# Normalised cross-attention followed by a top-1 routed expert feed-forward layer

A Trainium2 kernel in raw Bass, and a series of changes to it. Each change is traced through the code, then its result is given.

The kernel works on 8192 tokens as 64 tiles of 128 rows: groups of four tiles are normalised by DVE, then transposed and projected to Q by PE, which projects the context in `CT` to K and V; ScalarE copies the results out of PSUM. A second loop forms scores per tile, and DVE and ScalarE turn them into softmax exponentials in three rotating slots of `SB`, while Pool masks V and PE applies the output projection. Every eight tiles form a routing batch: DVE picks one of eight experts per token and computes a row, and Pool scatters token rows into the DRAM buffer `rows`. SP then loads blocks of 128 routed rows into the ring `RT`, the engines run the expert's two matmuls, and Pool's `home` scatters the result to `out`. Each hand-over between engines or DMAs is a named semaphore with a count, for instance per group, tile, batch, block or ring turn.

## The inputs

The reference program's inputs, by name, type and shape:

~~~text
x: float32 [128, 64, 128]
ctx_1024: float32 [128, 64, 128]
L0_xattn_Wq: float32 [128, 128]
L0_xattn_bq: float32 [128]
L0_xattn_Wk: float32 [128, 128]
L0_xattn_bk: float32 [128]
L0_xattn_Wv: float32 [128, 128]
L0_xattn_bv: float32 [128]
L0_xattn_Wo: float32 [128, 128]
L0_xattn_bo: float32 [128]
L0_ffn_Wr: float32 [8, 128]
L0_ffn_br: float32 [8]
L0_ffn_W1: float32 [8, 512, 128]
L0_ffn_b1: float32 [8, 512]
L0_ffn_W2: float32 [8, 128, 512]
L0_ffn_b2: float32 [8, 128]
~~~

## The kernel

This version passes the check below. Parts that the changes do not touch are left out, as marked.

~~~python
import concourse.bass as bass
from concourse import mybir
from contextlib import ExitStack
import numpy as np
P = 128
D = 128
SEQ = 64
BATCH = 128
TOK = BATCH * SEQ
NT = TOK // P
GT = 4
NG = NT // GT
GW = GT * P
H = 16
DK = D // H
HP = H // 2
E = 8
F = 512
FC = F // P
CAP = TOK + P
NB = TOK // P + E - 1
PADS = NB - TOK // P
ROWS = E * CAP + PADS * P
ST = 8
NS = NT // ST
RR = 8
ID, MU, RS = D, D + 1, D + 2
RW = D + 4
WEW = F + FC + D
EPS = 1e-5
SCALE = float(1.0 / np.sqrt(np.float32(DK)))
C_ID, C_TRI, C_ONE, C_OWN, C_DEN, C_SEL, C_PREF, C_BASE, C_LIM, C_BLK, C_EPS, C_1H, C_LE, C_END = np.cumsum(
    [0, P, P, P, 2 * DK, GT * 64, GT * P, E, E, NT, NB, 1, ST, E * E]).tolist()
(W_Q, W_K, W_V, W_BQ, W_BK, W_O, W_BV, W_BO, W_R, W_BR, W_END) = np.cumsum(
    [0, D, D, D, 1, 1, D, P, D, E, E]).tolist()
def constants():
    c = np.zeros((P, C_END), np.float32)
    p = np.arange(P)
    c[:, C_ID:C_ID + P] = np.eye(P)
    c[:, C_TRI:C_TRI + P] = p[:, None] < p[None, :]
    c[:, C_ONE:C_ONE + P] = 1
    for r in range(2):
        half = slice(SEQ * r, SEQ * r + SEQ)
        c[half, C_OWN + DK * r:C_OWN + DK * (r + 1)] = 1
        for t in range(GT):
            for z in range(2):
                c[half, C_DEN + 64 * t + 32 * z + 16 * z + DK * r + t:C_DEN + 64 * t + 32 * z + 16 * z + DK * (r + 1):GT] = 1
    for t in range(GT):
        c[:, C_SEL + P * t:C_SEL + P * (t + 1)] = (p[:, None] // DK == p[None, :] // DK) & (p[:, None] % DK == t)
    c[:, C_PREF:C_PREF + E] = E - np.arange(E)
    c[:, C_BASE:C_BASE + E] = CAP * np.arange(E)
    c[:, C_LIM:C_LIM + NT] = P * np.arange(NT)
    c[:, C_BLK:C_BLK + NB] = np.arange(NB)
    c[:, C_EPS] = EPS
    c[:, C_1H:C_1H + ST] = 1.5
    c[:, C_LE:C_LE + E * E] = (np.arange(E)[:, None] >= np.arange(E)[None, :]).reshape(-1)
    pad = np.zeros((P, RW), np.float32)
    pad[:, ID] = np.full(P, TOK, np.int32).view(np.float32)
    ids = np.ascontiguousarray(np.arange(TOK, dtype=np.int32).reshape(NT, P).T)
    return c, pad, ids
L_RD = 7
L_MUL = 8
L_X1 = 9
M_BN = L_X1 + 1
M_MOM = M_BN + ST - 1
M_SEED = 18
M_INV = (19, 20)
M_TR = L_X1 + 2
M_LG = M_TR + 1
M_TOP = 21
M_HOT = 22
M_RANK = 22
M_POS = 23
M_OUT = 23
INV_STEPS = 12
RK = 2 * P + 2 * ST * E
JS = 6
SOON = 2
STEPS = NT - ST + M_OUT - SOON + ST // 2
LAST = NT - ST + M_POS - SOON
# ... lines 81 to 83 left out
class Step:
# ... lines 85 to 87 left out
    def back(self, k):
        q, r = divmod(self.r - k, self.ring)
        return Step(self.it + q if q else self.it, r, self.ring)
    def turn(self, k):
        return self.it * (self.ring // k) + self.r // k + 1
    def batch(self, m):
# ... lines 94 to 96 left out
        return None if isinstance(j, int) and not 0 <= j < NS else j
    def routing(self, m):
        j = self.batch(m)
        if j is not None and j < JS:
            return j
        j = self.batch(m - SOON)
        return j if j is not None and j >= JS else None
def need(eng, sem, value):
    if not isinstance(value, int) or value > 0:
        eng.wait_ge(sem, value)
def steps(eng, first, last, ring, body, peel=0, tail=0):
    lo = -(-max(first, peel) // ring)
    hi = (last - tail) // ring
    for n in range(first, lo * ring):
        body(Step(n // ring, n % ring, ring))
    if hi - lo > 1:
        with eng.Fori(lo, hi) as it:
            for r in range(ring):
                body(Step(it, r, ring))
    else:
        hi = lo
    for n in range(hi * ring, last):
        body(Step(n // ring, n % ring, ring))
# ... lines 120 to 122 left out
def build(nc, x, ctxT, wts, we, w2, con, pad, ids, out):
    f32, i32 = mybir.dt.float32, mybir.dt.int32
    ALU, ACT, AX = mybir.AluOpType, mybir.ActivationFunctionType, mybir.AxisListType
    x_v = x.rearrange("(t p) d -> p t d", p=P)
    rows = nc.dram_tensor("rows", (ROWS, RW), f32).ap()
    ctx = ExitStack()
    with ctx:
        def sb(name, *shape, dt=f32):
            return ctx.enter_context(nc.sbuf_tensor(name, list(shape), dt))
        def sem(name):
            return ctx.enter_context(nc.semaphore(name))
        def sems(name, n):
            return [sem(f"{name}{i}") for i in range(n)]
        X = sb("X", P, NT, RW)
        BIG = sb("BIG", P, 3 * TOK)
        QT = BIG[:, 0:TOK]
        KT = BIG[:, TOK:2 * TOK]
        V = BIG[:, 2 * TOK:3 * TOK]
        C = sb("C", P, C_END)
        ident = C[:, C_ID:C_ID + P]
        W = sb("W", P, W_END)
        WQ, WK, WV, WO, BV = (W[:, a:a + D] for a in (W_Q, W_K, W_V, W_O, W_BV))
        BO = W[:, W_BO:W_BO + D]
        BQK = W[:, W_BQ:W_BQ + 2]
        WR, BR = W[:, W_R:W_R + E], W[:, W_BR:W_BR + E]
# ... lines 148 to 150 left out
        HALF, Y, YY = sb("HALF", P, ST), sb("Y", P, ST), sb("YY", P, ST)
        SD2 = sb("SD2", P, ST)
        LG, PREF = sb("LG", P, ST, E), sb("PREF", P, ST, E)
        TOP = sb("TOP", P, ST)
        HOT = sb("HOT", P, ST + 1, E, dt=mybir.dt.bfloat16)
        COUNT = sb("COUNT", P, 2, P, dt=mybir.dt.bfloat16)
        BASE = sb("BASE", P, E)
        BASE1 = sb("BASE1", 1, E)
        NB2 = NB - NB1
        CMP = W[0:1, W_Q:W_Q + E * max(NB1, NB2)]
        TB = W[0:1, W_BV:W_BV + 2 * NB2].rearrange("p (a n) -> p a n", a=2)
        TE = C[0:1, C_TRI:C_TRI + 10 * E].rearrange("p (a e) -> p a e", a=10)
        TI = C[0:1, C_ONE:C_ONE + 2 * E].rearrange("p (a e) -> p a e", a=2).bitcast(i32)
        TABI = sb("TABI", 1, 2, 2, NB, dt=i32)
        DONE = sb("DONE", 1, E + 1)
        POS = sb("POS", P, ST + 1, E)
        DEST = sb("DEST", P, ST)
        STAT, MS = sb("STAT", P, GT, 6), sb("MS", P, 4, GT)
        MV = sb("MV", P, 2, 2, GT)
        SD, RSTD = sb("SD", P, 2, GT), sb("RSTD", P, GT)
        KM = sb("KM", P, 2, HP, GW)
        SB = sb("SB", P, 3, H * SEQ)
        MX = sb("MX", P, 2, H)
        PT = sb("PT", P, 2, HP, P)
        XN = SB[:].rearrange("p r (t d) -> p (r t) d", d=D)[:, 0:2 * GT, :].rearrange("p (r t) d -> p r t d", r=2)
        XNT = SB[:, 1, :].rearrange("p (r w) -> p r w", r=2)
        CT = PT[:].rearrange("p r (k a) d -> p (r k) (a d)", k=2)
        VP = sb("VP", P, 2, 2, HP, 32)
        NUM = sb("NUM", P, 8, P)
        RD = sb("RD", P, 2, P)
        OT = sb("OT", P, 2, P)
# ... lines 182 to 192 left out
        assert at <= 2 * TOK
        at = 0
        RT, at = big(at, RR, RW)
        RN, at = big(at, 4, P)
        XT, at = big(at, 2, P)
        km = KM[:].rearrange("p r h k -> p (r h k)")
        W2 = km[:, 0:E * F].rearrange("p (e c d) -> p e c d", e=E, c=FC)
        WS = km[:, E * F:E * F + 4 * WEW].rearrange("p (r f) -> p r f", r=4)
        HT = SB[:, 0, :].rearrange("p (r f) -> p r f", r=2)
        YO = SB[:, 1, :].rearrange("p (r d) -> p r d", r=RR)
        assert at <= TOK
        IDS = sb("IDS", P, NT, dt=i32)
        DESTI = sb("DESTI", P, ST, dt=i32)
        CNTI = sb("CNTI", 1, E, dt=i32)
        PS = ctx.enter_context(nc.psum_tensor("PS", [P, 8 * 512], f32))
        def bank(k, n=1):
            return PS[:, 512 * k:512 * (k + n)]
        con_in, w_in, ids_in, w2_in = sem("con_in"), sem("w_in"), sem("ids_in"), sem("w2_in")
        x_in, ct_in = sems("x_in", 4), sems("ct_in", 4)
        stat_done, mv_done, sd_done, rstd_done, xn_done = (sem(n) for n in ("stat_done", "mv_done", "sd_done", "rstd_done", "xn_done"))
        xt_done, xnt_ready = sem("xt_done"), sem("xnt_ready")
        q_done, k_done, v_done = sem("q_done"), sem("k_done"), sem("v_done")
# ... lines 215 to 224 left out
        stat2, mv2, inv_step, scaled = (sem(n) for n in ("stat2", "mv2", "inv_step", "scaled"))
        num_kept, rdx_done, wr_mm, wr_ready = (sem(n) for n in ("num_kept", "rdx_done", "wr_mm", "wr_ready"))
        seed_step, sd2_done, inv2_done = sem("seed_step"), sem("sd2_done"), sem("inv2_done")
        id_done, xt2_done, x1t_ready = (sem(n) for n in ("id_done", "xt2_done", "x1t_ready"))
        lgp_done, lg_ready, top_done, eq_done, pref_done, best_done, hot_done = (
            sem(n) for n in ("lgp_done", "lg_ready", "top_done", "eq_done", "pref_done", "best_done", "hot_done"))
        rank_done, zero_row, pos_done, posm_done, dest_done, desti_done = (
            sem(n) for n in ("rank_done", "zero_row", "pos_done", "posm_done", "dest_done", "desti_done"))
        base_carry = sem("base_carry")
        routed, sent = sems("routed", 4), sem("sent")
        padr_in, pads_out = sem("padr_in"), sem("pads_out")
        cnt_ready, tab_step, tab_ready, early = sem("cnt_ready"), sem("tab_step"), sem("tab_ready"), sem("early")
        rt_in, ws_ready, y_out = sems("rt_in", RR), sem("ws_ready"), sems("y_out", RR)
        we_in, rn_done = sem("we_in"), sem("rn_done")
        bx_done, bxt_ready, h_done, hb_done, h_ready = (sem(n) for n in ("bx_done", "bxt_ready", "h_done", "hb_done", "h_ready"))
        y_done, yx_done, yo_ready = sem("y_done"), sem("yx_done"), sem("yo_ready")
        block = ctx.enter_context(nc.Block())
        @block.sync
        def _(sp):
            def load_group(s):
                def go(before):
                    if before:
                        sp.wait_ge(stat_done, s.n - 3)
                    sp.dma_start(X[:, bass.ds(s.n * GT, GT), 0:D], x_v[:, bass.ds(s.n * GT, GT), :]).then_inc(x_in[s.r], 16)
                    if isinstance(s.n, int) and s.n == 0:
                        sp.dma_start(C[:], con).then_inc(con_in, 16)
                        sp.dma_start(W[:], wts).then_inc(w_in, 16)
                        sp.dma_start(IDS[:], ids).then_inc(ids_in, 16)
                    if before:
                        sp.wait_ge(v_done, s.n - 3)
                        sp.wait_ge(k_done, s.n - 3)
                    sp.dma_start(CT[:, s.r, :], ctxT[:, bass.ds(s.n * GW, GW)]).then_inc(ct_in[s.r], 16)
                go(not isinstance(s.n, int) or s.n >= 4)
            steps(sp, 0, NG, 4, load_group, peel=4)
            sp.wait_ge(zeroed, 8)
            def spread(s):
                sp.wait_ge(q_kept, s.n + 1)
                sp.sem_inc(spread_go, 1)
                need(sp, s_done, GT * (s.n - 1))
                sp.sem_inc(spread_go, 1)
                at = bass.ds(s.n * GW, GW)
                for g in range(2):
                    for j in range(HP):
                        own = slice(SEQ * g + DK * j, SEQ * g + DK * (j + 1))
                        sp.dma_start(KM[own, s.r, j, :], KT[own, at]).then_inc(km_in[s.r], 16)
            steps(sp, 1, NG, 2, spread, peel=2)
            for r in range(2):
                sp.wait_ge(km_in[r], 16 * H * (NG // 2 - 1 + r))
            sp.dma_start(PADR[:], pad).then_inc(padr_in, 16)
            sp.dma_start(WE[:], we).then_inc(we_in, 16)
            sp.wait_ge(s_done, NT - GT)
            sp.dma_start(W2, w2).then_inc(w2_in, 16)
            sp.wait_ge(padr_in, 16)
            for k in range(PADS):
                sp.dma_start(rows[E * CAP + k * P:E * CAP + (k + 1) * P, :], PADR[:]).then_inc(pads_out, 16)
            def load_block(part):
                def load(s):
                    whole = not isinstance(s.n, int)
                    if whole or s.n < NB:
                        row = sp.value_load(TABI[0:1, part, 0, bass.ds(s.n, 1)], min_val=0, max_val=ROWS - P)
                        need(sp, y_out[s.r], 16 * s.it)
                        sp.dma_start(RT[:, s.r, :], rows[bass.ds(row, P), :]).then_inc(rt_in[s.r], 16)
                return load
            sp.wait_ge(tab_ready, 1)
            sp.wait_ge(s_done, NT)
            for q in range(4):
                sp.wait_ge(routed[q], 16 * ST // 4 * (J1 + 1))
            steps(sp, 0, 3 * RR, RR, load_block(0), peel=RR)
            sp.wait_ge(cnt_ready, 1)
            for e in range(E):
                load_block(0)(Step(3, e, RR))
                end = sp.value_load(CNTI[0:1, e:e + 1], min_val=0, max_val=ROWS - P)
                sp.dma_start(rows[bass.ds(end, P), :], PADR[:]).then_inc(pads_out, 16)
            sp.wait_ge(tab_ready, 2)
            sp.wait_ge(pads_out, 16 * (PADS + E))
            for q in range(4):
                sp.wait_ge(routed[q], 16 * NT // 4)
            steps(sp, NB1, NB, RR, load_block(1), peel=NB1 + RR)
        @block.gpsimd
        def _(pool):
            pool.wait_ge(ids_in, 16)
            nc.gpsimd.tensor_copy(X[:, :, ID:ID + 1].bitcast(i32), IDS[:].unsqueeze(2)).then_inc(id_done, 1)
            nc.gpsimd.memset(X[:, :, RS + 1:RW], 0.0).then_inc(id_done, 1)
            pool.wait_ge(bo_ready, 1)
            clear = KM[:].rearrange("p r h k -> p (r h k)").rearrange("p (c w) -> p c w", c=8)
            def stage1(n):
                pool.wait_ge(xn_done, n + 1)
                g = X[:, n * GT:(n + 1) * GT, 0:D]
                nc.gpsimd.tensor_tensor(g, g, BO.unsqueeze(1).to_broadcast([P, GT, D]), ALU.add).then_inc(xb_done, 1)
                if n < 8:
                    nc.gpsimd.memset(clear[:, n, :], 0.0).then_inc(zeroed, 1)
                if n == 8:
                    nc.gpsimd.memset(VP[:], 0.0).then_inc(vp_clear, 1)
                    pool.wait_ge(zeroed, 4)
                    pool.wait_ge(k_kept, 1)
                if 8 <= n < 12:
                    for k in range(4 * (n - 8), 4 * (n - 7)):
                        g, j = divmod(k, HP)
                        own = slice(SEQ * g + DK * j, SEQ * g + DK * (j + 1))
                        pool.dma_start(KM[own, 0, j, :], KT[own, 0:GW]).then_inc(km_first, 16)
            for n in range(NG):
                stage1(n)
            pool.wait_ge(v_kept, NG)
            pool.wait_ge(vp_clear, 1)
            pool.wait_ge(id_done, 2)
            last_row, last_token = pool.to_reg(ROWS - 1), pool.to_reg(TOK - 1)
            def newton(j, first, last):
                for k in range(first, last):
# ... lines 333 to 342 left out
                    op.then_inc(inv_step, 1)
                    pool.wait_ge(inv_step, INV_STEPS * j + k + 1)
            def masks(s):
                j = s.batch(M_INV[0])
                if j is not None and j < JS:
                    pool.wait_ge(seed_step, 4 * j + 4)
                    newton(j, 0, 6)
                j = s.batch(M_INV[1])
                if j is not None and j < JS:
                    newton(j, 6, INV_STEPS)
                t = s.n - 1
                if 0 <= t < NT:
                    need(pool, od_done, t - 1)
                    for z in range(2):
                        dst = VP[:, t % 2].rearrange("p b (c z) m -> p (b c) z m", z=2)[:, :, z, 16 * z:16 * z + 16].rearrange("p g (r w) -> p g r w", w=DK)
                        v = V[:, bass.ds(t * P, P)].rearrange("p (g z w) -> p g z w", z=2, w=DK)[:, :, z, :].unsqueeze(2).to_broadcast([P, 8, 2, DK])
                        own = C[:, C_OWN:C_OWN + 2 * DK].rearrange("p (r w) -> p r w", w=DK).unsqueeze(1).to_broadcast([P, 8, 2, DK])
                        last = nc.gpsimd.tensor_tensor(dst, v, own, ALU.mult)
                    last.then_inc(vp_done, 1)
                j = s.routing(M_OUT)
                if j is not None:
                    pool.wait_ge(dest_done, j + 1)
                    for q in range(4):
                        need(pool, routed[q], 16 * (ST // 4) * j)
                    pool.sem_inc(sent, 1)
                    nc.gpsimd.tensor_copy(DESTI[:], DEST[:]).then_inc(desti_done, 1)
                    pool.wait_ge(desti_done, j + 1)
                    pool.sem_inc(sent, 1)
                for t in range(ST):
                    j = s.routing(M_OUT + t // 2)
                    if j is not None:
                        pool.sem_inc(sent, 1)
                        nc.gpsimd.indirect_dma_start(
                            out=rows, out_offset=bass.IndirectOffsetOnAxis(ap=DESTI[:, t:t + 1], axis=0),
                            in_=X[:, j * ST + t, :], in_offset=None,
                            bounds_check=last_row, oob_is_err=False).then_inc(routed[t % 4], 16)
            def home(s):
                pool.wait_ge(yo_ready, s.n + 1)
                pool.sem_inc(sent, 1)
                nc.gpsimd.indirect_dma_start(
                    out=out, out_offset=bass.IndirectOffsetOnAxis(ap=RT[:, s.r, ID:ID + 1].bitcast(i32), axis=0),
                    in_=YO[:, s.r, :], in_offset=None, bounds_check=last_token, oob_is_err=False).then_inc(y_out[s.r], 16)
            for n in range(STEPS):
                masks(Step(n // ST, n % ST, ST))
                if n >= F0 + 3:
                    k = n - F0 - 3
                    home(Step(k // RR, k % RR, RR))
            steps(pool, STEPS - F0 - 3, NB, RR, home)
            for r in range(RR):
                pool.wait_ge(y_out[r], 16 * len(range(r, NB, RR)))
        @block.scalar
        def _(act):
            act.wait_ge(warm, 1)
            nc.scalar.activation(MX[:, 0, 0:1], MX[:, 1, 0:1], ACT.Sqrt)
            act.wait_ge(con_in, 16)
            def root(n, dst, src, slots, mv, sd, rstd):
                need(act, rstd, n + 1 - slots)
                act.wait_ge(mv, n + 1)
                nc.scalar.activation(dst, src, ACT.Sqrt, bias=C[:, C_EPS:C_EPS + 1]).then_inc(sd, 1)
            def keep(t):
                whole = not isinstance(t.n, int)
                if whole or t.n < NG:
                    root(t.n, SD[:, t.r, :], MV[:, t.r, 1, :], 2, mv_done, sd_done, rstd_done)
                if not whole and t.n == NG - 1:
                    nc.scalar.activation(MX[:, 0, 0:1], MX[:, 1, 0:1], ACT.Exp)
                if not whole and t.n < 1:
                    return
                s = t.back(1)
                act.wait_ge(xt_done, s.n + 1)
                need(act, q_done, s.n - 1)
                nc.scalar.copy(XNT[:, s.r, :], bank(s.r)).then_inc(xnt_ready, 1)
                if isinstance(s.n, int) and s.n == 0:
                    act.wait_ge(w_in, 16)
                act.wait_ge(k_done, s.n + 1)
                nc.scalar.activation(KT[:, bass.ds(s.n * GW, GW)], bank(4 + s.r), ACT.Identity, bias=BQK[:, 1:2]).then_inc(k_kept, 1)
                act.wait_ge(v_done, s.n + 1)
                nc.scalar.copy(V[:, bass.ds(s.n * GW, GW)], bank(6 + s.r)).then_inc(v_kept, 1)
                act.wait_ge(q_done, s.n + 1)
                nc.scalar.activation(QT[:, bass.ds(s.n * GW, GW)], bank(2 + s.r), ACT.Identity, bias=BQK[:, 0:1]).then_inc(q_kept, 1)
            steps(act, 0, NG + 1, 2, keep, peel=4, tail=2)
            def softmax(s):
                n = s.n
                if 4 <= n < NT + 4:
                    act.wait_ge(od_done, n - 3)
                    need(act, ot_ready, n - 11)
                    nc.scalar.copy(NUM[:, (n - 4) % 8, :], bank(6)[:, P * (n % 2):P * (n % 2) + P]).then_inc(num_kept, 1)
                if 2 <= n < NT + 2:
                    act.wait_ge(pt_done, 2 * (n - 2) + 1)
                    nc.scalar.copy(PT[:, n % 2, 0:4, :].rearrange("p a b -> p (a b)"), bank(4)).then_inc(pt_ready, 1)
                for i in range(4):
                    j = s.batch(M_TR + 2 * i)
                    if j is not None:
                        act.wait_ge(xt2_done, 4 * j + i + 1)
                        need(act, lgp_done, 4 * j - 3 + i)
                        nc.scalar.copy(X1T[:, i].rearrange("p t d -> p (t d)"), bank(6)[:, 2 * P:4 * P]).then_inc(x1t_ready, 1)
                if 2 <= n < NT + 2:
                    act.wait_ge(pt_done, 2 * (n - 2) + 2)
                    nc.scalar.copy(PT[:, n % 2, 4:8, :].rearrange("p a b -> p (a b)"), bank(4)).then_inc(pt_ready, 1)
                j = s.batch(M_SEED)
                if j is not None and j >= JS:
                    act.wait_ge(mv2, j + 1)
                    need(act, inv2_done, j - JS)
                    nc.scalar.activation(SD2[:], VAR2[:], ACT.Sqrt, bias=C[:, C_EPS:C_EPS + 1]).then_inc(sd2_done, 1)
                if n < NT:
                    act.wait_ge(sub_done, n + 1)
                    nc.scalar.activation(SB[:, n % 3, :], SB[:, n % 3, :], ACT.Exp, scale=SCALE).then_inc(exp_done, 1)
            def ffn(part):
                def stage(s):
                    whole = not isinstance(s.n, int)
                    if whole or 1 <= s.n < NB + 1:
                        b = s.back(1)
                        act.wait_ge(bx_done, b.n + 1)
                        need(act, h_done, b.n - 1)
                        nc.scalar.copy(XT[:, b.r % 2, :], bank(b.r % 2)[:, 0:P]).then_inc(bxt_ready, 1)
                    if whole or s.n < NB:
                        need(act, h_done, s.n - 3)
                        need(act, yx_done, s.n - 3)
                        ex = act.value_load(TABI[0:1, part, 1, bass.ds(s.n, 1)], min_val=0, max_val=E - 1)
                        nc.scalar.copy(WS[:, s.r % 4, :], WE[:, bass.ds(ex, 1), :].rearrange("p e f -> p (e f)")).then_inc(ws_ready, 1)
                    if whole or s.n >= 2:
                        b = s.back(2)
                        act.wait_ge(hb_done, b.n + 1)
                        nc.scalar.activation(HT[:, b.r % 2, :], HT[:, b.r % 2, :], ACT.Relu).then_inc(h_ready, 1)
                return stage
# ... lines 467 to 479 left out
        def _(dve):
# ... lines 481 to 497 left out
            def normalise(dst, src, mean, inv):
                return nc.vector.tensor_scalar(dst, src, mean, inv, ALU.subtract, ALU.mult)
            nc.vector.memset(MX[:, 1, 0:1], 1.0).then_inc(warm, 1)
            def stage1(s):
                whole = not isinstance(s.n, int)
                if whole or s.n < NG:
                    dve.wait_ge(x_in[s.r], 16 * (s.it + 1))
                    xg = X[:, bass.ds(s.n * GT, GT), 0:D]
                    need(dve, half_done, s.n)
                    for t in range(GT):
                        last = nc.vector.bn_stats(STAT[:, t, :], xg[:, t, :])
                    last.then_inc(stat_done, 1)
                    dve.wait_ge(stat_done, s.n + 1)
                    need(dve, xn_done, s.n - 1)
                    moments(s.n, STAT, MS, MV[:, s.r % 2, 0, :], MV[:, s.r % 2, 1, :], half_done, gap_done, mv_done, (sd_done, s.n - 1))
                if whole or 1 <= s.n < NG + 1:
                    b = s.back(1)
                    need(dve, xt_done, b.n - 1)
                    xb = X[:, bass.ds(b.n * GT, GT), 0:D]
                    inverse(b.n, RSTD[:], SD[:, b.r % 2, :], sd_done, rstd_done, xn_done)
                    for t in range(GT):
                        last = normalise(XN[:, b.r % 2, t, :], xb[:, t, :], MV[:, b.r % 2, 0, t:t + 1], RSTD[:, t:t + 1])
                    last.then_inc(xn_done, 1)
                if not whole and s.n == 1:
                    dve.wait_ge(w_in, 16)
                    dve.wait_ge(bo_mm, 1)
                    dve.wait_ge(wr_mm, 1)
                    nc.vector.tensor_tensor(BO, bank(7)[:, 0:D], BO, ALU.add).then_inc(bo_ready, 1)
                    nc.vector.scalar_tensor_tensor(WR, bank(7)[:, D:D + E], -1.0 / D, WR, ALU.mult, ALU.add).then_inc(wr_ready, 1)
            steps(dve, 0, NG + 1, 4, stage1, peel=4, tail=1)
            nc.vector.memset(HOT[:, ST, :], 0.0).then_inc(zero_row, 1)
            nc.vector.tensor_copy(COUNT[:].rearrange("p a b -> p (a b)"), C[:, C_TRI:C_TRI + 2 * P]).then_inc(zero_row, 1)
            nc.vector.tensor_copy(BASE[:], C[:, C_BASE:C_BASE + E]).then_inc(base_carry, 1)
            def stage3_early(s):
                j = s.routing(M_TOP)
                if j is not None:
# ... lines 534 to 542 left out
                    nc.vector.tensor_tensor(PREF[:], bank(7)[:, 2 * P + ST * E * (j % 2):2 * P + ST * E * (j % 2 + 1)].rearrange("p (t e) -> p t e", e=E),
                                            X[:, bass.ds(j * ST, ST), RS:RS + 1].to_broadcast([P, ST, E]), ALU.mult).then_inc(scaled, 1)
                    dve.wait_ge(scaled, j + 1)
                    nc.vector.tensor_tensor(LG[:], PREF[:], BR.unsqueeze(1).to_broadcast([P, ST, E]), ALU.add).then_inc(lg_ready, 1)
                    dve.wait_ge(lg_ready, j + 1)
                    nc.vector.tensor_reduce(TOP[:], LG[:], axis=AX.X, op=ALU.max).then_inc(top_done, 1)
                    dve.wait_ge(top_done, j + 1)
                    nc.vector.tensor_tensor(PREF[:], LG[:], TOP[:].unsqueeze(2).to_broadcast([P, ST, E]), ALU.is_ge).then_inc(eq_done, 1)
                j = s.routing(M_HOT)
                if j is not None:
                    dve.wait_ge(eq_done, j + 1)
                    nc.vector.tensor_tensor(LG[:], PREF[:], C[:, C_PREF:C_PREF + E].unsqueeze(1).to_broadcast([P, ST, E]), ALU.mult).then_inc(pref_done, 1)
                    dve.wait_ge(pref_done, j + 1)
                    nc.vector.tensor_reduce(TOP[:], LG[:], axis=AX.X, op=ALU.max).then_inc(best_done, 1)
                    dve.wait_ge(best_done, j + 1)
                    need(dve, rank_done, j)
# ... lines 559 to 561 left out
                if j is not None:
# ... lines 563 to 574 left out
                    need(dve, desti_done, j)
                    nc.vector.tensor_reduce(DEST[:], LG[:], axis=AX.X, op=ALU.add).then_inc(dest_done, 1)
            def stage2(s):
                n = s.n
                stage3_early(s)
                sc = bank(2 * (n % 2), 2).rearrange("p (h k) -> p h k", h=H)
                if n < NT:
                    dve.wait_ge(s_done, n + 1)
                    nc.vector.tensor_reduce(MX[:, n % 2, :], sc, axis=AX.X, op=ALU.max).then_inc(mx_done, 1)
                g, late = divmod(n - L_RD, GT)
                if late == 0 and 0 <= g < NG:
                    dve.wait_ge(od_done, GT * g + GT)
                    nc.vector.reciprocal(RD[:, g % 2, :], bank(5)[:, P * (g % 2):P * (g % 2) + P]).then_inc(rd_done, 1)
                if n < NT:
# ... lines 589 to 609 left out
            def stage3_late(s):
# ... lines 611 to 622 left out
                if j is not None and j < JS:
                    dve.wait_ge(mv2, j + 1)
                    nc.vector.tensor_scalar(VAR2[:], VAR2[:], EPS, None, ALU.add).then_inc(seed_step, 1)
                    dve.wait_ge(seed_step, 4 * j + 1)
                    nc.vector.tensor_scalar(YY[:].bitcast(i32), VAR2[:].bitcast(i32), 1, None, ALU.logical_shift_right).then_inc(seed_step, 1)
                    dve.wait_ge(seed_step, 4 * j + 2)
                    nc.vector.tensor_scalar(Y[:].bitcast(i32), YY[:].bitcast(i32), -1.0, float(0x5f3759df), ALU.mult, ALU.add).then_inc(seed_step, 1)
                    dve.wait_ge(seed_step, 4 * j + 3)
                    nc.vector.tensor_scalar(HALF[:], VAR2[:], 0.5, None, ALU.mult).then_inc(seed_step, 1)
                    dve.wait_ge(seed_step, 4 * j + 4)
            made = [0]
            def link(ins):
                made[0] += 1
                ins.then_inc(tab_step, 1)
                dve.wait_ge(tab_step, made[0])
            def row(k):
                return TE[0:1, k, :]
# ... lines 640 to 643 left out
            def blocks_of(dst, base, more):
                link(nc.vector.scalar_tensor_tensor(TI[:, 0, :], base, more, first, ALU.add, ALU.subtract))
                link(nc.vector.tensor_scalar(TI[:, 1, :], TI[:, 0, :], 7, None, ALU.logical_shift_right))
                link(nc.vector.tensor_copy(row(dst), TI[:, 1, :]))
            def running_sum(dst, src):
                link(nc.vector.tensor_tensor(square, row(src).unsqueeze(1).to_broadcast([1, E, E]), upper, ALU.mult))
                link(nc.vector.tensor_reduce(row(dst), square, axis=AX.X, op=ALU.add))
            def passed(n, upto):
                past = CMP[0:1, 0:n * E].rearrange("p (i e) -> p i e", e=E)
                link(nc.vector.tensor_tensor(past, C[0:1, C_BLK:C_BLK + n].unsqueeze(2).to_broadcast([1, n, E]),
                                             row(upto).unsqueeze(1).to_broadcast([1, n, E]), ALU.is_ge))
                link(nc.vector.tensor_reduce(TB[0:1, 0, 0:n], past, axis=AX.X, op=ALU.add))
            def starts(n, gain):
                past = CMP[0:1, 0:n * E].rearrange("p (i e) -> p i e", e=E)
                link(nc.vector.tensor_tensor(past, past, row(gain).unsqueeze(1).to_broadcast([1, n, E]), ALU.mult))
                link(nc.vector.tensor_reduce(TB[0:1, 1, 0:n], past, axis=AX.X, op=ALU.add))
            def table(n):
                if n == NT - 6:
                    dve.wait_ge(early, 1)
                    blocks_of(FULL, BASE1[:], 0.0)
                if n == NT - 5:
                    running_sum(UPTO, FULL)
                if n == NT - 3:
                    passed(NB1, UPTO)
                if n == NT - 2:
                    link(nc.vector.tensor_scalar(TABI[:, 0, 1, 0:NB1], TB[0:1, 0, 0:NB1], float(E - 1), None, ALU.min))
                    link(nc.vector.tensor_scalar(row(GAIN), row(FULL), -float(P), float(CAP), ALU.mult, ALU.add))
                if n == NT:
                    starts(NB1, GAIN)
                    nc.vector.tensor_tensor(TABI[:, 0, 0, 0:NB1], TB[0:1, 1, 0:NB1], C[0:1, C_LIM:C_LIM + NB1], ALU.add).then_inc(tab_ready, 1)
                if n == NT + 5:
                    link(nc.vector.tensor_tensor(row(LEFT), row(FULL), row(UPTO), ALU.subtract))
                    link(nc.vector.tensor_scalar(row(LEFT), row(LEFT), float(NB1), 0.0, ALU.add, ALU.max))
                if n == NT + 6:
                    link(nc.vector.memset(DONE[:], 0.0))
                    link(nc.vector.tensor_tensor(DONE[:, 0:E], row(LEFT), row(FULL), ALU.min))
                    link(nc.vector.tensor_scalar(row(NEXT), DONE[:, 1:E + 1], float(P), float(CAP), ALU.mult, ALU.add))
                if n == LAST:
                    dve.wait_ge(base_carry, NS + 1)
                    nc.vector.tensor_copy(CNTI[:], BASE[0:1, :]).then_inc(cnt_ready, 1)
                    blocks_of(ALL, BASE[0:1, :], float(P - 1))
                if n == LAST + 1:
                    link(nc.vector.tensor_tensor(row(REM), row(ALL), DONE[:, 0:E], ALU.subtract))
                    running_sum(UPTO2, REM)
                    link(nc.vector.scalar_tensor_tensor(row(GAIN2), row(ALL), -float(P), row(NEXT), ALU.mult, ALU.add))
                if n == LAST + 2:
                    passed(NB - NB1, UPTO2)
                    link(nc.vector.tensor_scalar(TABI[:, 1, 1, NB1:NB], TB[0:1, 0, 0:NB - NB1], float(E - 1), None, ALU.min))
                if n == LAST + 3:
                    starts(NB - NB1, GAIN2)
                    link(nc.vector.scalar_tensor_tensor(TB[0:1, 0, 0:NB - NB1], DONE[:, 0:1].to_broadcast([1, NB - NB1]), float(P),
                                                        TB[0:1, 1, 0:NB - NB1], ALU.mult, ALU.add))
                    nc.vector.tensor_tensor(TABI[:, 1, 0, NB1:NB], TB[0:1, 0, 0:NB - NB1], C[0:1, C_LIM:C_LIM + NB - NB1], ALU.add).then_inc(tab_ready, 1)
            def ffn(s):
                whole = not isinstance(s.n, int)
                if whole or s.n < NB:
                    need(dve, bx_done, s.n - 3)
                    dve.wait_ge(rt_in[s.r], 16 * (s.it + 1))
                    nc.vector.tensor_scalar(RN[:, s.r % 4, :], RT[:, s.r, 0:D], RT[:, s.r, MU:MU + 1], RT[:, s.r, RS:RS + 1],
                                            ALU.subtract, ALU.mult).then_inc(rn_done, 1)
                if whole or 2 <= s.n < NB + 2:
                    b = s.back(2)
                    dve.wait_ge(h_done, b.n + 1)
                    need(dve, y_done, b.n - 1)
                    nc.vector.tensor_tensor(HT[:, b.r % 2, :].rearrange("p (c t) -> p c t", c=FC),
                                            bank(2 + b.r % 2).rearrange("p (c t) -> p c t", c=FC),
                                            WS[:, b.r % 4, F:F + FC].unsqueeze(2).to_broadcast([P, FC, P]),
                                            ALU.add).then_inc(hb_done, 1)
                if whole or s.n >= 3:
                    b = s.back(3)
                    need(dve, y_out[b.r], 16 * b.it)
                    dve.wait_ge(y_done, b.n + 1)
                    nc.vector.tensor_tensor(YO[:, b.r, :], bank(4 + b.r % 2)[:, 0:D],
                                            WS[:, b.r % 4, F + FC:WEW], ALU.add).then_inc(yx_done, 1)
                    dve.wait_ge(yx_done, b.n + 1)
                    nc.vector.tensor_tensor(YO[:, b.r, :], YO[:, b.r, :], RT[:, b.r, 0:D], ALU.add).then_inc(yo_ready, 1)
            dve.wait_ge(xb_done, NG)
            for n in range(F0):
                stage2(Step(n // ST, n % ST, ST))
# ... lines 723 to 732 left out
        def _(pe):
            pe.wait_ge(con_in, 16)
            pe.wait_ge(w_in, 16)
            nc.tensor.matmul(bank(7)[:, 0:D], BV, WO, start=True, stop=True).then_inc(bo_mm, 1)
            nc.tensor.matmul(bank(7)[:, D:D + E], C[:, C_ONE:C_ONE + P], WR, start=True, stop=True).then_inc(wr_mm, 1)
            def scores(n):
                grp, t = divmod(n, GT)
                for g in range(2):
                    for b in range(2):
                        rows_g = slice(SEQ * g, SEQ * (g + 1))
                        last = nc.tensor.matmul(bank(2 * (n % 2) + g)[SEQ * b:SEQ * (b + 1), :],
                                                QT[rows_g, n * P + SEQ * b:n * P + SEQ * (b + 1)],
                                                KM[rows_g, grp % 2, :, t * P + SEQ * b:t * P + SEQ * (b + 1)],
                                                start=True, stop=True)
                last.then_inc(s_done, 1)
            def stage1(s):
                pe.wait_ge(ct_in[s.r], 16 * (s.it + 1))
                need(pe, k_kept, s.n - 1)
                nc.tensor.matmul(bank(4 + s.r % 2), WK, CT[:, s.r, :], start=True, stop=True).then_inc(k_done, 1)
                pe.wait_ge(xn_done, s.n + 1)
                need(pe, xnt_ready, s.n - 1)
                for t in range(GT):
                    last = nc.tensor.transpose(bank(s.r % 2)[:, t * P:(t + 1) * P], XN[:, s.r % 2, t, :], ident)
                last.then_inc(xt_done, 1)
                need(pe, v_kept, s.n - 1)
                if isinstance(s.n, int) and s.n == 1:
                    pe.wait_ge(bo_ready, 1)
                    pe.wait_ge(wr_ready, 1)
                for b in range(2 * GT):
                    for r in range(2):
                        h = slice(SEQ * r, SEQ * r + SEQ)
                        last = nc.tensor.matmul(bank(6 + s.r % 2)[h, b * SEQ:(b + 1) * SEQ], CT[:, s.r, b * SEQ:(b + 1) * SEQ],
                                                WV[:, h], start=True, stop=True)
                last.then_inc(v_done, 1)
                pe.wait_ge(xnt_ready, s.n + 1)
                if isinstance(s.n, int) and s.n == NG - 1:
                    pe.wait_ge(km_first, 16 * H)
                    scores(0)
                need(pe, q_kept, s.n - 1)
                nc.tensor.matmul(bank(2 + s.r % 2), WQ, XNT[:, s.r % 2, :], start=True, stop=True).then_inc(q_done, 1)
            steps(pe, 0, NG, 4, stage1, peel=4, tail=4)
            pe.wait_ge(q_kept, NG)
            pe.wait_ge(v_kept, NG)
            ones = C[:, C_DEN:C_DEN + 64 * GT].rearrange("p (t z m) -> p t z m", t=GT, z=2)
            def transposes(n, half):
# ... lines 778 to 781 left out
            def stage2(s):
# ... lines 783 to 790 left out
                if 0 <= m < NT:
                    pe.wait_ge(exp_done, m + 1)
                    need(pe, pt_ready, 2 * m)
                    transposes(m, 0)
# ... lines 795 to 809 left out
                if 0 <= m < NT:
                    nc.tensor.matmul(bank(7)[:, P:2 * P], OT[:, m % 2, :], WO, start=True, stop=True).then_inc(wo_done, 1)
                for i in range(4):
                    j = s.batch(M_LG + 2 * i)
# ... lines 814 to 867 left out
            def ffn(part):
                def stage(s):
                    whole = not isinstance(s.n, int)
                    def expert():
                        return pe.value_load(TABI[0:1, part, 1, bass.ds(s.back(2).n, 1)], min_val=0, max_val=E - 1)
                    if whole or s.n < NB:
                        transpose_rows(s)
                    if whole or 1 <= s.n < NB + 1:
                        b = s.back(1)
                        pe.wait_ge(bxt_ready, b.n + 1)
                        pe.wait_ge(ws_ready, b.n + 1)
                        need(pe, hb_done, b.n - 1)
                        for c in range(FC):
                            last = nc.tensor.matmul(bank(2 + b.r % 2)[:, c * P:(c + 1) * P], WS[:, b.r % 4, c * P:(c + 1) * P],
                                                    XT[:, b.r % 2, :], start=True, stop=True)
                            if c == 1 and (whole or s.n >= 2):
                                ex = expert()
                        last.then_inc(h_done, 1)
                    elif s.n >= 2:
                        ex = expert()
                    if whole or s.n >= 2:
                        b = s.back(2)
                        pe.wait_ge(h_ready, b.n + 1)
                        need(pe, yx_done, b.n - 1)
                        for c in range(FC):
                            w = W2[:, bass.ds(ex, 1), c, :].rearrange("p a d -> p (a d)")
                            last = nc.tensor.matmul(bank(4 + b.r % 2)[:, 0:D], HT[:, b.r % 2, c * P:(c + 1) * P], w,
                                                    start=c == 0, stop=c == FC - 1)
                        last.then_inc(y_done, 1)
                return stage
# ... lines 898 to 915 left out
def kernel(x, ctx_1024, L0_xattn_Wq, L0_xattn_bq, L0_xattn_Wk, L0_xattn_bk, L0_xattn_Wv, L0_xattn_bv,
# ... lines 917 to 919 left out
    def lay(a):
        return np.ascontiguousarray(a)
# ... lines 922 to 938 left out
    args = [nc.dram_tensor("in_" + k, a.shape, mybir.dt.from_np(a.dtype), kind="ExternalInput").ap()
            for k, a in arrays.items()]
    out = nc.dram_tensor("out", (TOK, D), mybir.dt.float32, kind="ExternalOutput").ap()
# ... lines 942 to 945 left out
~~~

## The check

Each version is built for the chip and then run in the instruction-level simulator with its race detector on. The run must end, and the outputs must be finite and agree with the reference within bounds. A version can fail by a data race (a PSUM bank conflict among them), a semaphore race, a deadlock, NaN or inf, wrong values, a read of memory that it has not written, or a refusal by the build. The simulator fills memory that was never written with NaN and refuses most reads of bytes that still belong to an earlier tile.

## Change 1, to the kernel above

~~~diff
--- before.py
+++ after.py
@@ -23,7 +23,7 @@
 ROWS = E * CAP + PADS * P
 ST = 8
 NS = NT // ST
-RR = 8
+RR = 16
 ID, MU, RS = D, D + 1, D + 2
 RW = D + 4
 WEW = F + FC + D
@@ -199,10 +199,10 @@
         W2 = km[:, 0:E * F].rearrange("p (e c d) -> p e c d", e=E, c=FC)
         WS = km[:, E * F:E * F + 4 * WEW].rearrange("p (r f) -> p r f", r=4)
         HT = SB[:, 0, :].rearrange("p (r f) -> p r f", r=2)
-        YO = SB[:, 1, :].rearrange("p (r d) -> p r d", r=RR)
+        YO = SB[:, 1:3, :].rearrange("p s (r d) -> p (s r) d", d=D)
         assert at <= TOK
         IDS = sb("IDS", P, NT, dt=i32)
-        DESTI = sb("DESTI", P, ST, dt=i32)
+        DESTI = sb("DESTI", P, 2, ST, dt=i32)
         CNTI = sb("CNTI", 1, E, dt=i32)
         PS = ctx.enter_context(nc.psum_tensor("PS", [P, 8 * 512], f32))
         def bank(k, n=1):
@@ -289,10 +289,12 @@
             sp.wait_ge(s_done, NT)
             for q in range(4):
                 sp.wait_ge(routed[q], 16 * ST // 4 * (J1 + 1))
-            steps(sp, 0, 3 * RR, RR, load_block(0), peel=RR)
+            for n in range(NB1 - E):
+                load_block(0)(Step(n // RR, n % RR, RR))
             sp.wait_ge(cnt_ready, 1)
             for e in range(E):
-                load_block(0)(Step(3, e, RR))
+                n = NB1 - E + e
+                load_block(0)(Step(n // RR, n % RR, RR))
                 end = sp.value_load(CNTI[0:1, e:e + 1], min_val=0, max_val=ROWS - P)
                 sp.dma_start(rows[bass.ds(end, P), :], PADR[:]).then_inc(pads_out, 16)
             sp.wait_ge(tab_ready, 2)
@@ -363,17 +365,17 @@
                 if j is not None:
                     pool.wait_ge(dest_done, j + 1)
                     for q in range(4):
-                        need(pool, routed[q], 16 * (ST // 4) * j)
+                        need(pool, routed[q], 16 * (ST // 4) * (j - 1))
                     pool.sem_inc(sent, 1)
-                    nc.gpsimd.tensor_copy(DESTI[:], DEST[:]).then_inc(desti_done, 1)
+                    nc.gpsimd.tensor_copy(DESTI[:, j % 2, :], DEST[:]).then_inc(desti_done, 1)
                     pool.wait_ge(desti_done, j + 1)
                     pool.sem_inc(sent, 1)
                 for t in range(ST):
-                    j = s.routing(M_OUT + t // 2)
+                    j = s.routing(M_OUT + t)
                     if j is not None:
                         pool.sem_inc(sent, 1)
                         nc.gpsimd.indirect_dma_start(
-                            out=rows, out_offset=bass.IndirectOffsetOnAxis(ap=DESTI[:, t:t + 1], axis=0),
+                            out=rows, out_offset=bass.IndirectOffsetOnAxis(ap=DESTI[:, j % 2, t:t + 1], axis=0),
                             in_=X[:, j * ST + t, :], in_offset=None,
                             bounds_check=last_row, oob_is_err=False).then_inc(routed[t % 4], 16)
             def home(s):
@@ -382,12 +384,12 @@
                 nc.gpsimd.indirect_dma_start(
                     out=out, out_offset=bass.IndirectOffsetOnAxis(ap=RT[:, s.r, ID:ID + 1].bitcast(i32), axis=0),
                     in_=YO[:, s.r, :], in_offset=None, bounds_check=last_token, oob_is_err=False).then_inc(y_out[s.r], 16)
-            for n in range(STEPS):
+            for n in range(STEPS + ST // 2):
                 masks(Step(n // ST, n % ST, ST))
                 if n >= F0 + 3:
                     k = n - F0 - 3
                     home(Step(k // RR, k % RR, RR))
-            steps(pool, STEPS - F0 - 3, NB, RR, home)
+            steps(pool, STEPS + ST // 2 - F0 - 3, NB, RR, home)
             for r in range(RR):
                 pool.wait_ge(y_out[r], 16 * len(range(r, NB, RR)))
         @block.scalar
@@ -658,17 +660,17 @@
                 link(nc.vector.tensor_tensor(past, past, row(gain).unsqueeze(1).to_broadcast([1, n, E]), ALU.mult))
                 link(nc.vector.tensor_reduce(TB[0:1, 1, 0:n], past, axis=AX.X, op=ALU.add))
             def table(n):
-                if n == NT - 6:
+                if n == NT - 8:
                     dve.wait_ge(early, 1)
                     blocks_of(FULL, BASE1[:], 0.0)
+                if n == NT - 7:
+                    running_sum(UPTO, FULL)
                 if n == NT - 5:
-                    running_sum(UPTO, FULL)
-                if n == NT - 3:
                     passed(NB1, UPTO)
-                if n == NT - 2:
+                if n == NT - 4:
                     link(nc.vector.tensor_scalar(TABI[:, 0, 1, 0:NB1], TB[0:1, 0, 0:NB1], float(E - 1), None, ALU.min))
                     link(nc.vector.tensor_scalar(row(GAIN), row(FULL), -float(P), float(CAP), ALU.mult, ALU.add))
-                if n == NT:
+                if n == NT - 2:
                     starts(NB1, GAIN)
                     nc.vector.tensor_tensor(TABI[:, 0, 0, 0:NB1], TB[0:1, 1, 0:NB1], C[0:1, C_LIM:C_LIM + NB1], ALU.add).then_inc(tab_ready, 1)
                 if n == NT + 5:
~~~

The change doubles the RT/YO ring (RR) and DESTI, issues one scatter per step, lets a batch's DESTI copy wait on one batch fewer, and builds the first block table earlier. Two things are to be checked: whether the lowered routed[q] wait proves that batch j - 2's scatters have finished with DESTI[:, j % 2, :], and whether early is raised without work that DVE does after step NT - 8.

Scatter `t` of a batch adds 16 to `routed[t % 4]`, so one batch adds 32 to each of the four semaphores. Batches 0 to 5 lie `ST` = 8 steps apart and the scatters fill eight steps, so all of batches 0 and 1 are issued before batch 2's copy at step 39. Batch 1's wait was for 0, which `need` skips. Batch 2 waits for `16 * (ST // 4) * (j - 1)` = 32, while 64 can arrive on `routed[0]`.

The DMA page of the Trainium skill says the engines of one DMA post their increments independently, and that two DMAs in flight can fill each other's count. So 32 may include batch 1's increments while a scatter of batch 0 is unfinished. The wait does not prove that batch 0 has left `DESTI[:, 0, :]`, which the copy overwrites.

The wait on `early` now stands in DVE's `table` at n = `NT - 8` = 56. The fault at Pool's step 39 stands whatever raises `early`. SP's wait for `16 * ST // 4 * (J1 + 1)` has lost its guard too, but comes later, behind `sp.wait_ge(s_done, NT)`.

Verdict: it fails with a semaphore race.

Result: the version failed with a semaphore race.

~~~text
SemaphoreRace: Pool (I-1939) waits for semaphore $179 routed0 >= 32, which can be met by Pool (I-1801) (incremented it to 16), Pool (I-1834) (incremented it to 32) and also by Pool (I-1871) (incremented it to 48), Pool (I-1904) (incremented it to 64): on hardware the wait may pass after either.
~~~

## Change 2, to the kernel above

~~~diff
--- before.py
+++ after.py
@@ -29,8 +29,8 @@
 WEW = F + FC + D
 EPS = 1e-5
 SCALE = float(1.0 / np.sqrt(np.float32(DK)))
-C_ID, C_TRI, C_ONE, C_OWN, C_DEN, C_SEL, C_PREF, C_BASE, C_LIM, C_BLK, C_EPS, C_1H, C_LE, C_END = np.cumsum(
-    [0, P, P, P, 2 * DK, GT * 64, GT * P, E, E, NT, NB, 1, ST, E * E]).tolist()
+C_ID, C_EPS, C_TRI, C_ONE, C_OWN, C_DEN, C_SEL, C_PREF, C_BASE, C_LIM, C_BLK, C_1H, C_LE, C_END = np.cumsum(
+    [0, P, 1, P, P, 2 * DK, GT * 64, GT * P, E, E, NT, NB, ST, E * E]).tolist()
 (W_Q, W_K, W_V, W_BQ, W_BK, W_O, W_BV, W_BO, W_R, W_BR, W_END) = np.cumsum(
     [0, D, D, D, 1, 1, D, P, D, E, E]).tolist()
 def constants():
@@ -410,7 +410,7 @@
                 s = t.back(1)
                 act.wait_ge(xt_done, s.n + 1)
                 need(act, q_done, s.n - 1)
-                nc.scalar.copy(XNT[:, s.r, :], bank(s.r)).then_inc(xnt_ready, 1)
+                nc.scalar.copy(XNT[:, s.r, :], bank(3 if isinstance(s.n, int) and s.n == NG - 1 else s.r)).then_inc(xnt_ready, 1)
                 if isinstance(s.n, int) and s.n == 0:
                     act.wait_ge(w_in, 16)
                 act.wait_ge(k_done, s.n + 1)
@@ -445,7 +445,7 @@
                     nc.scalar.activation(SD2[:], VAR2[:], ACT.Sqrt, bias=C[:, C_EPS:C_EPS + 1]).then_inc(sd2_done, 1)
                 if n < NT:
                     act.wait_ge(sub_done, n + 1)
-                    nc.scalar.activation(SB[:, n % 3, :], SB[:, n % 3, :], ACT.Exp, scale=SCALE).then_inc(exp_done, 1)
+                    nc.scalar.activation(SB[:, (n + 2) % 3, :], SB[:, (n + 2) % 3, :], ACT.Exp, scale=SCALE).then_inc(exp_done, 1)
             def ffn(part):
                 def stage(s):
                     whole = not isinstance(s.n, int)
~~~

The change moves C_EPS within the constants, has ScalarE copy the last group's XNT from bank(3), and shifts the SB slot that Exp rewrites to (n + 2) % 3. Two things are to be checked: whether bank(3) holds the last group's transposes when xt_done releases that copy, and whether SB[:, (n + 2) % 3, :] is the slot that sub_done n + 1 announces and exp_done's readers use.

PE's `stage1` runs on a ring of 4, so group 15 has `s.r` = 3 and its transposes go to `bank(s.r % 2)`, bank 1. `xt_done` 16 announces bank 1. Bank 3 is filled by the Q matmul through `bank(2 + s.r % 2)`, last for group 13, and `need(act, q_done, s.n - 1)` covers that write. The copy therefore takes group 13's queries: wrong values, which only the comparison of outputs would show. Moving `C_EPS` is harmless, since uses go by name and `C_TRI` and `C_ONE` stay adjacent.

The removed Exp line takes tile n from `SB[:, n % 3, :]` once `sub_done` reaches n + 1, and the diff changes nothing on DVE. At `sub_done` 1 the data of tile 0 is in slot 0, but Exp now reads slot (0 + 2) % 3 = 2.

Earlier, `XN` took `2 * GT` rows of `D`, which is exactly slot 0, and `XNT` took slot 1. Slot 2 is first filled by tile 2, announced by `sub_done` 3, and Exp does not wait for that. Its first execution reads a slot that nothing has written.

Verdict: it reads memory that it has not written, or goes out of bounds.

Result: the version read memory that it had not written, or went out of bounds.

~~~text
RuntimeError: Attempt to read data for sbuf tensor SB (id: 35) accessed memory that's uninitialized
~~~

## Change 3, to the kernel above

This one passes the check and is taken as given; some later changes start from it.

~~~diff
--- before.py
+++ after.py
@@ -231,7 +231,7 @@
         rank_done, zero_row, pos_done, posm_done, dest_done, desti_done = (
             sem(n) for n in ("rank_done", "zero_row", "pos_done", "posm_done", "dest_done", "desti_done"))
         base_carry = sem("base_carry")
-        routed, sent = sems("routed", 4), sem("sent")
+        routed, sent = sems("routed", 8), sem("sent")
         padr_in, pads_out = sem("padr_in"), sem("pads_out")
         cnt_ready, tab_step, tab_ready, early = sem("cnt_ready"), sem("tab_step"), sem("tab_ready"), sem("early")
         rt_in, ws_ready, y_out = sems("rt_in", RR), sem("ws_ready"), sems("y_out", RR)
~~~

## Change 4, on top of change 3

~~~diff
--- before.py
+++ after.py
@@ -23,7 +23,7 @@
 ROWS = E * CAP + PADS * P
 ST = 8
 NS = NT // ST
-RR = 8
+RR = 16
 ID, MU, RS = D, D + 1, D + 2
 RW = D + 4
 WEW = F + FC + D
@@ -199,10 +199,10 @@
         W2 = km[:, 0:E * F].rearrange("p (e c d) -> p e c d", e=E, c=FC)
         WS = km[:, E * F:E * F + 4 * WEW].rearrange("p (r f) -> p r f", r=4)
         HT = SB[:, 0, :].rearrange("p (r f) -> p r f", r=2)
-        YO = SB[:, 1, :].rearrange("p (r d) -> p r d", r=RR)
+        YO = SB[:, 1:3, :].rearrange("p s (r d) -> p (s r) d", d=D)
         assert at <= TOK
         IDS = sb("IDS", P, NT, dt=i32)
-        DESTI = sb("DESTI", P, ST, dt=i32)
+        DESTI = sb("DESTI", P, 2, ST, dt=i32)
         CNTI = sb("CNTI", 1, E, dt=i32)
         PS = ctx.enter_context(nc.psum_tensor("PS", [P, 8 * 512], f32))
         def bank(k, n=1):
@@ -287,18 +287,20 @@
                 return load
             sp.wait_ge(tab_ready, 1)
             sp.wait_ge(s_done, NT)
-            for q in range(4):
-                sp.wait_ge(routed[q], 16 * ST // 4 * (J1 + 1))
-            steps(sp, 0, 3 * RR, RR, load_block(0), peel=RR)
+            for q in range(8):
+                sp.wait_ge(routed[q], 16 * ST // 4 * ((J1 + 2 - q // 4) // 2))
+            for n in range(NB1 - E):
+                load_block(0)(Step(n // RR, n % RR, RR))
             sp.wait_ge(cnt_ready, 1)
             for e in range(E):
-                load_block(0)(Step(3, e, RR))
+                n = NB1 - E + e
+                load_block(0)(Step(n // RR, n % RR, RR))
                 end = sp.value_load(CNTI[0:1, e:e + 1], min_val=0, max_val=ROWS - P)
                 sp.dma_start(rows[bass.ds(end, P), :], PADR[:]).then_inc(pads_out, 16)
             sp.wait_ge(tab_ready, 2)
             sp.wait_ge(pads_out, 16 * (PADS + E))
-            for q in range(4):
-                sp.wait_ge(routed[q], 16 * NT // 4)
+            for q in range(8):
+                sp.wait_ge(routed[q], 16 * NT // 8)
             steps(sp, NB1, NB, RR, load_block(1), peel=NB1 + RR)
         @block.gpsimd
         def _(pool):
@@ -363,26 +365,26 @@
                 if j is not None:
                     pool.wait_ge(dest_done, j + 1)
                     for q in range(4):
-                        need(pool, routed[q], 16 * (ST // 4) * j)
+                        need(pool, routed[4 * (j % 2) + q], 16 * (ST // 4) * (j // 2))
                     pool.sem_inc(sent, 1)
-                    nc.gpsimd.tensor_copy(DESTI[:], DEST[:]).then_inc(desti_done, 1)
+                    nc.gpsimd.tensor_copy(DESTI[:, j % 2, :], DEST[:]).then_inc(desti_done, 1)
                     pool.wait_ge(desti_done, j + 1)
                     pool.sem_inc(sent, 1)
                 for t in range(ST):
-                    j = s.routing(M_OUT + t // 2)
+                    j = s.routing(M_OUT + t)
                     if j is not None:
                         pool.sem_inc(sent, 1)
                         nc.gpsimd.indirect_dma_start(
-                            out=rows, out_offset=bass.IndirectOffsetOnAxis(ap=DESTI[:, t:t + 1], axis=0),
+                            out=rows, out_offset=bass.IndirectOffsetOnAxis(ap=DESTI[:, j % 2, t:t + 1], axis=0),
                             in_=X[:, j * ST + t, :], in_offset=None,
-                            bounds_check=last_row, oob_is_err=False).then_inc(routed[t % 4], 16)
+                            bounds_check=last_row, oob_is_err=False).then_inc(routed[4 * (j % 2) + t % 4], 16)
             def home(s):
                 pool.wait_ge(yo_ready, s.n + 1)
                 pool.sem_inc(sent, 1)
                 nc.gpsimd.indirect_dma_start(
                     out=out, out_offset=bass.IndirectOffsetOnAxis(ap=RT[:, s.r, ID:ID + 1].bitcast(i32), axis=0),
                     in_=YO[:, s.r, :], in_offset=None, bounds_check=last_token, oob_is_err=False).then_inc(y_out[s.r], 16)
-            for n in range(STEPS):
+            for n in range(STEPS + ST // 2):
                 masks(Step(n // ST, n % ST, ST))
                 if n >= F0 + 3:
                     k = n - F0 - 3
~~~

The change doubles RR and DESTI, spreads YO over two SB slots, issues one scatter per step, splits routed by batch parity, and lengthens Pool's step loop by ST // 2. Two things are to be checked: whether the routed waits prove that batch j - 2 has finished with DESTI[:, j % 2, :], and whether Pool's loop and the following steps call run home exactly once per block.

Each batch adds 2 × 16 to each of the four semaphores of its parity. Before batch j there are j // 2 batches of that parity, and the copy waits for `16 * (ST // 4) * (j // 2)` on those four. Batch j's own scatters follow the wait in Pool's program, so the count is reached only when batch j - 2 and its predecessors of that parity are complete. `DESTI[:, j % 2, :]` is free.

`STEPS` is 81, so the loop now runs steps 0 to 84 and calls `home` for blocks 0 to 84 - F0 - 3 = 81 - F0. The call `steps(pool, STEPS - F0 - 3, NB, RR, home)` still starts at 78 - F0. Four blocks are sent home twice.

Take such a block k. The first `home` raises `y_out[k % 16]`, which satisfies `need(sp, y_out[s.r], 16 * s.it)` for block k + 16, so SP loads that block into the same `RT` slot. The second `home` waits only for `yo_ready` k + 1, already reached, and reads `RT[:, s.r, ID:ID + 1]`. Through DVE it is ordered behind block k's turn of `rt_in`, not the next one. The read races with SP's load.

Verdict: it fails with a data race.

Result: the version failed with a data race.

~~~text
RaceCondition: Single-core race (core 0)
READ(BIG) without proper synchronization with prior op WRITE(BIG) that updates rt_in11 to 32, but this READ only waited on rt_in11 >= 16. The prior op is SDMA packets on HWDGE queue of SP (qSPDynamicHW) engines 0,1,2,3,4,5,6,7,8,9,10,11,12,13,14,15 (#315 on engine 0).
Prior Instruction I-913 :  SP DMACopy out=[dt.float32@BIG_set+1452:[[24576, 128], [1, 132]], R64[SP_bcreg0_lo:SP_bcreg0_hi]] in=[dt.float32@rows_set:R[SP_tmp_911][[132, 128], [1, 132]], R64[SP_bcreg0_lo:SP_bcreg0_hi]] queue=qSPDynamicHW mode=Copy oob_is_err=True cce_op=AluOpType.bypass single_packet=False ant_dge_precooked=True  update:S[rt_in11]+=16
[cut]
~~~

## Change 5, on top of change 3

This one passes the check and is taken as given; later changes start from it.

~~~diff
--- before.py
+++ after.py
@@ -23,7 +23,7 @@
 ROWS = E * CAP + PADS * P
 ST = 8
 NS = NT // ST
-RR = 8
+RR = 16
 ID, MU, RS = D, D + 1, D + 2
 RW = D + 4
 WEW = F + FC + D
@@ -199,10 +199,10 @@
         W2 = km[:, 0:E * F].rearrange("p (e c d) -> p e c d", e=E, c=FC)
         WS = km[:, E * F:E * F + 4 * WEW].rearrange("p (r f) -> p r f", r=4)
         HT = SB[:, 0, :].rearrange("p (r f) -> p r f", r=2)
-        YO = SB[:, 1, :].rearrange("p (r d) -> p r d", r=RR)
+        YO = SB[:, 1:3, :].rearrange("p s (r d) -> p (s r) d", d=D)
         assert at <= TOK
         IDS = sb("IDS", P, NT, dt=i32)
-        DESTI = sb("DESTI", P, ST, dt=i32)
+        DESTI = sb("DESTI", P, 2, ST, dt=i32)
         CNTI = sb("CNTI", 1, E, dt=i32)
         PS = ctx.enter_context(nc.psum_tensor("PS", [P, 8 * 512], f32))
         def bank(k, n=1):
@@ -287,18 +287,20 @@
                 return load
             sp.wait_ge(tab_ready, 1)
             sp.wait_ge(s_done, NT)
-            for q in range(4):
-                sp.wait_ge(routed[q], 16 * ST // 4 * (J1 + 1))
-            steps(sp, 0, 3 * RR, RR, load_block(0), peel=RR)
+            for q in range(8):
+                sp.wait_ge(routed[q], 16 * ST // 4 * ((J1 + 2 - q // 4) // 2))
+            for n in range(NB1 - E):
+                load_block(0)(Step(n // RR, n % RR, RR))
             sp.wait_ge(cnt_ready, 1)
             for e in range(E):
-                load_block(0)(Step(3, e, RR))
+                n = NB1 - E + e
+                load_block(0)(Step(n // RR, n % RR, RR))
                 end = sp.value_load(CNTI[0:1, e:e + 1], min_val=0, max_val=ROWS - P)
                 sp.dma_start(rows[bass.ds(end, P), :], PADR[:]).then_inc(pads_out, 16)
             sp.wait_ge(tab_ready, 2)
             sp.wait_ge(pads_out, 16 * (PADS + E))
-            for q in range(4):
-                sp.wait_ge(routed[q], 16 * NT // 4)
+            for q in range(8):
+                sp.wait_ge(routed[q], 16 * NT // 8)
             steps(sp, NB1, NB, RR, load_block(1), peel=NB1 + RR)
         @block.gpsimd
         def _(pool):
@@ -363,31 +365,31 @@
                 if j is not None:
                     pool.wait_ge(dest_done, j + 1)
                     for q in range(4):
-                        need(pool, routed[q], 16 * (ST // 4) * j)
+                        need(pool, routed[4 * (j % 2) + q], 16 * (ST // 4) * (j // 2))
                     pool.sem_inc(sent, 1)
-                    nc.gpsimd.tensor_copy(DESTI[:], DEST[:]).then_inc(desti_done, 1)
+                    nc.gpsimd.tensor_copy(DESTI[:, j % 2, :], DEST[:]).then_inc(desti_done, 1)
                     pool.wait_ge(desti_done, j + 1)
                     pool.sem_inc(sent, 1)
                 for t in range(ST):
-                    j = s.routing(M_OUT + t // 2)
+                    j = s.routing(M_OUT + t)
                     if j is not None:
                         pool.sem_inc(sent, 1)
                         nc.gpsimd.indirect_dma_start(
-                            out=rows, out_offset=bass.IndirectOffsetOnAxis(ap=DESTI[:, t:t + 1], axis=0),
+                            out=rows, out_offset=bass.IndirectOffsetOnAxis(ap=DESTI[:, j % 2, t:t + 1], axis=0),
                             in_=X[:, j * ST + t, :], in_offset=None,
-                            bounds_check=last_row, oob_is_err=False).then_inc(routed[t % 4], 16)
+                            bounds_check=last_row, oob_is_err=False).then_inc(routed[4 * (j % 2) + t % 4], 16)
             def home(s):
                 pool.wait_ge(yo_ready, s.n + 1)
                 pool.sem_inc(sent, 1)
                 nc.gpsimd.indirect_dma_start(
                     out=out, out_offset=bass.IndirectOffsetOnAxis(ap=RT[:, s.r, ID:ID + 1].bitcast(i32), axis=0),
                     in_=YO[:, s.r, :], in_offset=None, bounds_check=last_token, oob_is_err=False).then_inc(y_out[s.r], 16)
-            for n in range(STEPS):
+            for n in range(STEPS + ST // 2):
                 masks(Step(n // ST, n % ST, ST))
                 if n >= F0 + 3:
                     k = n - F0 - 3
                     home(Step(k // RR, k % RR, RR))
-            steps(pool, STEPS - F0 - 3, NB, RR, home)
+            steps(pool, STEPS + ST // 2 - F0 - 3, NB, RR, home)
             for r in range(RR):
                 pool.wait_ge(y_out[r], 16 * len(range(r, NB, RR)))
         @block.scalar
@@ -658,17 +660,17 @@
                 link(nc.vector.tensor_tensor(past, past, row(gain).unsqueeze(1).to_broadcast([1, n, E]), ALU.mult))
                 link(nc.vector.tensor_reduce(TB[0:1, 1, 0:n], past, axis=AX.X, op=ALU.add))
             def table(n):
-                if n == NT - 6:
+                if n == NT - 8:
                     dve.wait_ge(early, 1)
                     blocks_of(FULL, BASE1[:], 0.0)
+                if n == NT - 7:
+                    running_sum(UPTO, FULL)
                 if n == NT - 5:
-                    running_sum(UPTO, FULL)
-                if n == NT - 3:
                     passed(NB1, UPTO)
-                if n == NT - 2:
+                if n == NT - 4:
                     link(nc.vector.tensor_scalar(TABI[:, 0, 1, 0:NB1], TB[0:1, 0, 0:NB1], float(E - 1), None, ALU.min))
                     link(nc.vector.tensor_scalar(row(GAIN), row(FULL), -float(P), float(CAP), ALU.mult, ALU.add))
-                if n == NT:
+                if n == NT - 2:
                     starts(NB1, GAIN)
                     nc.vector.tensor_tensor(TABI[:, 0, 0, 0:NB1], TB[0:1, 1, 0:NB1], C[0:1, C_LIM:C_LIM + NB1], ALU.add).then_inc(tab_ready, 1)
                 if n == NT + 5:
~~~

## Change 6, on top of change 5

~~~diff
--- before.py
+++ after.py
@@ -23,7 +23,7 @@
 ROWS = E * CAP + PADS * P
 ST = 8
 NS = NT // ST
-RR = 16
+RR = 8
 ID, MU, RS = D, D + 1, D + 2
 RW = D + 4
 WEW = F + FC + D
~~~

The change sets RR from 16 back to 8, leaving the YO view over two SB slots and the rewritten block loads in place. Two things are to be checked: whether every user of RT, YO, rt_in and y_out agrees on slot and turn for each block, and whether SP's y_out waits in load_block can always be met by home calls that Pool reaches without those loads.

`RT`, `rt_in` and `y_out` are all sized by `RR`, now 8. SP builds `Step(n // RR, n % RR, RR)` and Pool `Step(k // RR, k % RR, RR)`, so block n has slot n % 8 and turn n // 8 on both. DVE's `ffn` waits for `16 * (s.it + 1)` on `rt_in[s.r]`, and `back` lowers the turn when a slot wraps. `YO` offers 16 rows of 128 columns; rows 0 to 7 fill `SB[:, 1, :]`, clear of `HT` in slot 0. Four divides 8, so `s.r % 4` and `b.r % 2` still alternate across a wrap.

A load of block n ≥ 8 waits for `home` of block n - 8. That needs `yo_ready` n - 7, which DVE raises in `ffn` at `s.n` = n - 5 through `s.back(3)`. PE's second matmul and ScalarE's Relu for that block stand at `s.n` = n - 6 through `s.back(2)`. So it needs loads only through block n - 5, which SP issued earlier.

The first eight loads wait for 0, which `need` skips. In Pool's loop each `home` follows the `masks` of the same step as in the first kernel, whose ring was also 8; the `masks` of the added steps 81 to 84 hold only scatters, which wait for no load. Pool's loop ends at block 81 - F0 and `steps` starts at 82 - F0, so each `home` runs once.

Verdict: it passes the check.

Result: the version passed the check.

## Change 7, on top of change 5

~~~diff
--- before.py
+++ after.py
@@ -371,7 +371,7 @@
                     pool.wait_ge(desti_done, j + 1)
                     pool.sem_inc(sent, 1)
                 for t in range(ST):
-                    j = s.routing(M_OUT + t)
+                    j = s.routing(M_OUT + t // 2)
                     if j is not None:
                         pool.sem_inc(sent, 1)
                         nc.gpsimd.indirect_dma_start(
~~~

The change issues the scatters of a routing batch two per step instead of one, keeping the doubled DESTI, the eight routed semaphores and the lengthened step loop. Two things are to be checked: whether each of the eight scatters is issued once and after its batch's DESTI copy, and whether the counts on routed[4 * (j % 2) + t % 4] still belong to one batch at a time.

The copy of batch j into `DESTI[:, j % 2, :]` stands in `masks` ahead of the scatter loop, followed by `pool.wait_ge(desti_done, j + 1)`. Scatters 0 and 1 use offset `M_OUT + 0`, the copy's own step, and scatters 6 and 7 use `M_OUT + 3`. Each `t` therefore matches one step per batch, at or after the copy. The last batch copies at step 56 + 23 - 2 = 77 and ends at step 80; the loop runs through step 84, so all eight scatters are issued.

Within a batch, `t % 4` takes each value twice, which puts 32 on each of the batch's four semaphores. Batch j + 1 uses the other four. Batch j waits for `16 * (ST // 4) * (j // 2)` on its own four before its scatters: exactly the sum of all earlier batches of its parity. No later increment can be in flight to complete that count, so batch j - 2 has released its `DESTI` half.

SP's waits count (J1 + 2) // 2 even and (J1 + 1) // 2 odd batches. The next batch of each parity is held behind that count by Pool. The final 128 is four batches of 32.

Verdict: it passes the check.

Result: the version passed the check.
